# A change to a kernel

A Trainium2 kernel in raw Bass for eight cores. Each change is traced through the code before it is run; then its result is given, and at the end why.

## The inputs

From the reference program:

~~~python
kernel_name = 'mk_seq_preln_d1_jaxref_1024_10f608'
def setup_inputs(seed: int = 0):
    np.random.seed(seed)
    _w = jnp.asarray
    def _L0_attn_setup():
        import jax, jax.numpy as jnp
        import numpy as np
        DIM = 1024
        HEADS = 16
        DHEAD = 64
        INNER = HEADS * DHEAD
        B, N = (1, 2048)
        ROPE_BASE = 10000.0
        LN_EPS = 1e-05
        def rope_tables(seq_len, d, dtype):
            theta = 1.0 / ROPE_BASE ** (jnp.arange(0, d, 2, dtype=dtype) / d)
            pos = jnp.arange(seq_len, dtype=dtype)
            freqs = pos[:, None] * theta[None, :]
            emb = jnp.concatenate([freqs, freqs], axis=-1)
            return (jnp.cos(emb), jnp.sin(emb))
        def apply_rotary(x, cos, sin):
            x1, x2 = (x[..., ::2], x[..., 1::2])
            x_rot = jnp.stack([-x2, x1], axis=-1).reshape(x.shape)
            return x * cos + x_rot * sin
        key = jax.random.key(seed)
        ks = jax.random.split(key, 6)
        x = jax.random.normal(ks[0], (B, N, DIM), dtype=jnp.float32)
        gamma = jnp.ones((DIM,), dtype=jnp.float32)
        Wq = jax.random.normal(ks[1], (DIM, INNER), dtype=jnp.float32) * 0.02
        Wkv = jax.random.normal(ks[2], (DIM, 2 * INNER), dtype=jnp.float32) * 0.02
        W_bilinear = jnp.eye(DHEAD, dtype=jnp.float32)[None] + jax.random.normal(ks[3], (HEADS, DHEAD, DHEAD), dtype=jnp.float32) * 0.02
        Wo = jax.random.normal(ks[4], (INNER, DIM), dtype=jnp.float32) * 0.02
        return {'x': x, 'gamma': gamma, 'Wq': Wq, 'Wkv': Wkv, 'W_bilinear': W_bilinear, 'Wo': Wo}
    _L0_attn_in = _L0_attn_setup()
    def _L0_ffn_setup():
        import jax, jax.numpy as jnp
        import numpy as np
        B, S, D, H, E, K = (4, 1024, 1024, 2048, 8, 2)
        key = jax.random.key(seed)
        ks = jax.random.split(key, 5)
        s = 0.02
        return {'x': jax.random.normal(ks[0], (B, S, D), jnp.float32), 'W1': jax.random.normal(ks[1], (E, H, D), jnp.float32) * s, 'b1': jnp.zeros((E, H), jnp.float32), 'W2': jax.random.normal(ks[2], (E, D, H), jnp.float32) * s, 'b2': jnp.zeros((E, D), jnp.float32), 'Wg': jax.random.normal(ks[3], (E, D), jnp.float32) * s, 'bg': jnp.zeros((E,), jnp.float32)}
    _L0_ffn_in = _L0_ffn_setup()
    _d = {
        "L0_attn_x": _L0_attn_in["x"],
        "L0_attn_gamma": _L0_attn_in["gamma"],
        "L0_attn_Wq": _L0_attn_in["Wq"],
        "L0_attn_Wkv": _L0_attn_in["Wkv"],
        "L0_attn_W_bilinear": _L0_attn_in["W_bilinear"],
        "L0_attn_Wo": _L0_attn_in["Wo"],
        "L0_ffn_W1": _L0_ffn_in["W1"],
        "L0_ffn_b1": _L0_ffn_in["b1"],
        "L0_ffn_W2": _L0_ffn_in["W2"],
        "L0_ffn_b2": _L0_ffn_in["b2"],
        "L0_ffn_Wg": _L0_ffn_in["Wg"],
        "L0_ffn_bg": _L0_ffn_in["bg"],
    }
    _x0 = _d["L0_attn_x"]
    _d["L0_attn_x"] = jax.random.normal(jax.random.fold_in(jax.random.key(seed), 1), (4, 4096, 1024), dtype=_x0.dtype)
    del _x0
    return _d
~~~

## The kernel

This version passes the check below. Parts that the changes do not touch are left out, as marked.

~~~python
import itertools
import numpy as np
import ml_dtypes
from contextlib import ExitStack
import concourse.bass as bass
import concourse.mybir as mybir
from concourse.bass_utils import run_bass_kernel_spmd
F32 = mybir.dt.float32
BF16 = mybir.dt.bfloat16
U32 = mybir.dt.uint32
AF = mybir.ActivationFunctionType
ALU = mybir.AluOpType
AX = mybir.AxisListType
SEQ = 4096
OWN = 2048
D = 1024
H = 16
DH = 64
NPAIR = 8
HID = 2048
NEXP = 8
EPS = 1e-5
SHIFT = 40.0
CAP = 640
NJ = CAP // 128
HC = CAP // 2
NY = 4
XW = D + 8
NP = 7
VT = 384
NR = 6
KB = 1024
GUESS = 1593424000.0
SBUF_BYTES = 207 * 1024
class Arena:
    def __init__(self, nc, st):
        self.words = SBUF_BYTES // 4
        self.t = st.enter_context(nc.sbuf_tensor("arena", [128, self.words], F32))
        self.off = 0
        self.marks = []
    def _alloc(self, bytes_pp):
        off = (self.off + 63) // 64 * 64
        assert off + bytes_pp <= SBUF_BYTES, f"arena overflow: {off}+{bytes_pp}"
        self.off = off + bytes_pp
        return off
    def f32(self, cols, rows=128):
        off = self._alloc(cols * 4)
        return self.t[0:rows, off // 4: off // 4 + cols]
    def bf16(self, cols, rows=128):
        off = self._alloc(cols * 2 + (cols * 2) % 4)
        nw = (cols * 2 + 3) // 4
        return self.t[0:rows, off // 4: off // 4 + nw].bitcast(BF16)[:, 0:cols]
    def u32(self, cols):
        return self.f32(cols).bitcast(U32)
    def mark(self):
        self.marks.append(self.off)
    def reset(self):
        self.off = self.marks.pop()
class Sems:
    def __init__(self, nc, st):
        self.nc, self.st, self.of = nc, st, {}
    def __getitem__(self, name):
        if name not in self.of:
            self.of[name] = self.st.enter_context(self.nc.semaphore("s_" + name))
        return self.of[name]
def build_nc():
    nc = bass.Bass("TRN2", target_bir_lowering=False)
    dt = nc.dram_tensor
    x_roll = dt("x_roll", [SEQ, D], F32, kind="ExternalInput").ap()
# ... lines 70 to 91 left out
    aod = dt("aod", [7, 128, OWN], BF16).ap()
    out = dt("out", [OWN + CAP, D], F32, kind="ExternalOutput").ap()
    with ExitStack() as st:
        S = Sems(nc, st)
        A = Arena(nc, st)
        PB = st.enter_context(nc.psum_tensor("PB", [128, 4096], F32))
# ... lines 98 to 148 left out
        A.off = base
        r_wo = A.bf16(8 * D)
        r_x = [A.f32(D) for _ in range(NR)]
        f_tT = [A.bf16(D), c_wbt]
        assert A.off <= base + 43 * KB
        A.off = base + 131 * KB
# ... lines 155 to 174 left out
        A.off = base + 135 * KB
        a_aoT = A.bf16(8 * OWN)
# ... lines 177 to 180 left out
        A.off = base + 99 * KB
        f_w1 = [A.bf16(8 * HID), None]
        A.off = base + 49 * KB
        f_w2 = [A.bf16(16 * D), None]
        A.off = base + 135 * KB
        f_w1[1] = A.bf16(8 * HID)
        f_w2[1] = A.bf16(16 * D)
        A.off = p_off
# ... lines 189 to 191 left out
        A.off = k1_off
        n_x += [A.f32(D) for _ in range(2)]
        A.off = v1_off
        n_x += [A.f32(D) for _ in range(6)]
        assert A.off <= v1_end
        def ones_of(g):
            return a_v[g].rearrange("p (b f) -> p b f", f=192)[:, :, 64:128]
        def values_of(g, i):
            return a_v[g][:, 2 * i * VT:(2 * i + 2) * VT].rearrange(
                "p (b k f) -> p b k f", k=3, f=64)[:, :, 0:3:2, :]
        BEHIND, LAST = 7, 40
# ... lines 203 to 221 left out
        def units_of(q):
            if q == 0:
# ... lines 224 to 228 left out
                return
            v0 = 0 if q % 2 else 8
            v = [("v", v0 + c) for c in range(8 if q < 7 else 0)]
            yield from (("q", 0), ("q", 1), ("s", 0), ("q", 2), ("s", 1), ("b", 0), ("q", 3),
                        ("s", 2), ("b", 1), ("k", 0), ("s", 3), ("b", 2), ("k", 1), ("r", 0),
                        ("b", 3))
            for c in range(2, 8):
# ... lines 236 to 241 left out
                yield "r", c - 1
            yield from v[6:8] if q < 7 else (("w", 8),)
            yield "r", 7
            yield "w", 7
            yield "n", 1
            yield "w", 5
            yield "t", 0
            yield "w", 6
            yield "z", 0
        def units_of_end():
            for i in range(8):
                yield "o", i
            for c in range(3):
                m, n = 4 * c, 8 * c
                o = [("o", n + 8 + k) for k in range(8)]
                for k in range(3):
                    yield from (("l", n + 2 * k), o[k], ("l", n + 2 * k + 1), ("w", 2))
                yield from (("l", n + 6), ("w", 3), ("l", n + 7), ("e", m), ("e", m + 1), o[3],
                            ("e", m + 2), ("e", m + 3), ("a", m), ("a", m + 1), ("x", m),
                            ("a", m + 2), ("a", m + 3))
                if c:
                    yield "p", c - 1
                yield from (("x", m + 1), ("w", 2), ("g", m), ("x", m + 2), ("w", 2),
                            ("g", m + 1), o[4], ("x", m + 3), o[5], ("g", m + 2), o[6],
                            ("g", m + 3), o[7])
            for i in range(24, 32):
                yield "l", i
            yield from (("e", 12), ("e", 13), ("e", 14), ("e", 15), ("a", 12), ("a", 13),
                        ("x", 12), ("a", 14), ("a", 15), ("x", 13), ("p", 2), ("g", 12),
                        ("x", 14), ("g", 13), ("x", 15), ("g", 14), ("g", 15), ("p", 3))
        unit_no, raw_no, raw_of, turn_no, last_n = {}, {}, {}, {}, {}
        for q in range(NPAIR):
            for kind, i in units_of(q):
                if kind not in "rsw":
                    unit_no[q, kind, i] = len(unit_no)
                if kind in "kq":
                    raw_of[len(raw_no)] = (q, kind, i)
# ... lines 279 to 281 left out
                if kind == "n":
                    last_n[q] = i
        for kind, i in units_of_end():
            if kind not in "wea":
                unit_no[8, kind, i] = len(unit_no)
        UNITS = len(unit_no)
        evac, n_fe, n_fx = {}, 0, 0
        for (q, kind, i), u in unit_no.items():
            if kind == "x":
                n_fx += 1
                evac[u] = "fx", n_fx
            else:
                n_fe += 1
                evac[u] = "fe", n_fe
        def emptied(e, q, kind, i):
            sem, count = evac[unit_no[q, kind, i]]
            e.wait_ge(S[sem], count)
        FILLED = [off for off in range(6, 128) if off % 32 not in (1, 2, 3)]
        FILLED_END = [off for off in range(24, 128) if off % 32 not in (1, 2, 3)]
        COST = {"o": 1.0, "l": 1.0, "x": 0.7, "g": 0.4, "w": 1.0, "p": 2.0, "e": 0.2, "a": 0.2}
        def pieces_in(kind, i):
            return {"k": 8, "q": 8, "v": 8, "o": 7, "x": 4, "g": 4, "w": i}.get(kind, 1)
        def pieces_of(q):
            for kind, i in units_of(q) if q < 8 else units_of_end():
                for piece in range(pieces_in(kind, i)):
                    yield kind, i, piece, piece == pieces_in(kind, i) - 1
        def piece_count(q):
            return sum(1 for _ in pieces_of(q))
        def pieces_due(q, off):
            if off not in FILLED:
                return 0
            n, span, at = piece_count(q), len(FILLED), FILLED.index(off)
            return (at + 1) * n // span - at * n // span
        def group_of(q):
            return (q + 1) // 2
        def piece_pe(e, q, kind, i, piece, last):
            if kind in "rswea":
                return
            u = unit_no[q, kind, i]
            bank = pb[6 + u % 2]
            if piece == 0 and u >= 2:
                sem, count = evac[u - 2]
                e.wait_ge(S[sem], count)
            if q == 8:
                r = end_piece_pe(e, kind, i, piece, bank)
            elif kind in "kq":
                w = a_wk if kind == "k" else a_wq
                if piece == 0 and i == 0:
                    e.wait_ge(S["wsc"], 2 * q + 2)
                if piece == 0 and q == 0:
                    e.wait_ge(S["xt"], 4 * i + 4)
                r = e.matmul(bank, w[:, piece * 128:(piece + 1) * 128],
                             a_xnT[:, piece, i * 512:(i + 1) * 512],
                             start=(piece == 0), stop=(piece == 7))
            elif kind == "v":
                g = group_of(q)
                tile = 2 * i + piece // 4
                if piece == 0 and i in (0, 8):
                    e.wait_ge(S["wvs"], g + 1)
                for d in (piece % 4 * 2, piece % 4 * 2 + 1):
                    r = e.matmul(bank[:, (tile % 2) * 256:(tile % 2 + 1) * 256],
                                 a_xnT[:, d, tile * 128:(tile + 1) * 128],
                                 a_wv[:, d * 256:(d + 1) * 256],
                                 start=(d == 0), stop=(d == 7))
            elif kind == "b":
                e.wait_ge(S["qr"], 4 * q + i + 1)
                e.wait_ge(S["wbs"], 1)
                for hp in range(2):
                    r = e.matmul(bank[hp * 64:hp * 64 + 64, :],
                                 c_wbt[hp * 64:hp * 64 + 64,
                                       (2 * q + hp) * 64:(2 * q + hp + 1) * 64],
                                 a_qr[i % 2][hp * 64:hp * 64 + 64, :], start=True, stop=True)
            elif kind == "n":
                if i < 2:
                    e.wait_ge(S["sqk"], 8 * q + 4 * i + 4)
                else:
                    e.wait_ge(S["sqq"], 4 * q + 4)
                for c in range(4):
                    r = e.matmul(bank[32 * c:32 * c + 32, :], c_ones128b[:, 0:32],
                                 (a_sqq if i == 2 else a_sqk)[c], start=True, stop=True)
            elif kind == "t":
                e.wait_ge(S["km"], q + 1)
                e.transpose(bank[0:1, 0:128], s_nm[:, 3:4], c_identf)
                r = e.transpose(bank[0:1, 128:256], s_nm[:, 2:3], c_identf)
            else:
                e.wait_ge(S["bch"], 10 * q + 10)
                r = e.matmul(bank[:, 0:1], c_onesrow, s_bv[0:1, 10:11], start=True, stop=True)
            if last:
                r.then_inc(S["fu"], 1)
        def weights_dve(e, q):
            gam = c_gamma.unsqueeze(2).broadcast_to((128, 8, 128))
# ... lines 373 to 383 left out
        def unit_dve(e, q, kind, i):
# ... lines 385 to 391 left out
            bank = pb[6 + u % 2]
            e.wait_ge(S["fu"], u + 1)
            if kind in "kq":
                n = raw_no[q, kind, i]
# ... lines 396 to 412 left out
            elif kind == "b":
# ... lines 414 to 417 left out
                if q:
                    e.wait_ge(S["fu"], unit_no[q - 1, "n", 2] + 1)
                e.tensor_tensor(out=a_sqq[i], in0=a_qT[q % 2][:, toks], in1=a_qT[q % 2][:, toks],
                                op=ALU.mult).then_inc(S["sqq"], 1)
            elif kind == "n":
                if q:
                    e.wait_ge(S["fu"], unit_no[q - 1, "t", 0] + 1)
                e.tensor_reduce(s_nm[:, i:i + 1], bank, axis=AX.X, op=ALU.max).then_inc(S["fe"], 1)
                if i == last_n[q]:
# ... lines 427 to 433 left out
        def turn_dve(e, q, kind, i, toks):
# ... lines 435 to 441 left out
            if kind == "r":
# ... lines 443 to 447 left out
                if i >= 4:
                    e.wait_ge(S["fu"], unit_no[q, "n", 0] + 1)
                elif q:
                    e.wait_ge(S["fu"], unit_no[q - 1, "n", 1] + 1)
                e.tensor_tensor(out=a_sqk[i % 4], in0=a_kT[q % 2][:, toks],
                                in1=a_kT[q % 2][:, toks], op=ALU.mult).then_inc(S["sqk"], 1)
            else:
                if 4 * q + i >= 2:
                    pq, pi = (4 * q + i - 2) // 4, (4 * q + i - 2) % 4
                    e.wait_ge(S["fu"], unit_no[pq, "b", pi] + 1)
                e.tensor_tensor(out=a_qr[i % 2], in0=a_t1[n % 3], in1=a_sw[n % 3],
                                op=ALU.add).then_inc(S["qr"], 1)
        def swap_dma(e, q, kind, i):
            n, u = raw_no[q, kind, i], unit_no[q, kind, i]
            e.wait_ge(S["fe"], u + 1)
            if n >= 3:
                pq, pk, pi = raw_of[n - 3]
                if pk == "k":
                    e.wait_ge(S["kt"], 8 * pq + pi + 1)
                else:
                    e.wait_ge(S["qr"], 4 * pq + pi + 1)
            even, odd, _ = swap_sems(n)
            e.dma_start(out=a_sw[n % 3][0:128:2, :], in_=a_raw[n % 3][1:128:2, :]).then_inc(
                even, 16)
            e.dma_start(out=a_sw[n % 3][1:128:2, :], in_=a_raw[n % 3][0:128:2, :]).then_inc(
                odd, 16)
        def swap_sems(n):
            if n < 12:
                return S[f"swe{n % 3}"], S[f"swo{n % 3}"], 16 * (n // 3 + 1)
            return S[f"spe{n % 3}"], S[f"spo{n % 3}"], 16 * (n // 3 - 3)
        def swapped(e, n):
            even, odd, count = swap_sems(n)
            e.wait_ge(even, count)
            e.wait_ge(odd, count)
        tok4 = f_ix.rearrange("p (m e) -> p m e", e=8)
        mx3 = f_mx.rearrange("p (m e) -> p m e", e=8)
        def by_tile(ap):
            return ap.rearrange("p (m e) -> p m e", e=8)
        def over8(ap4):
            return ap4.unsqueeze(2).broadcast_to((128, 4, 8))
        def end_piece_pe(e, kind, i, piece, bank):
            m, oh = i // 2, i % 2
            if kind == "o":
                if i == 0 and piece == 0:
                    e.wait_ge(S["wo"], 16)
                    e.wait_ge(S["aol"], 16 * 7)
                if i == 24 and piece == 0:
                    e.wait_ge(S["quo"], 28)
# ... lines 496 to 536 left out
        def end_unit_dve(e, kind, i):
# ... lines 538 to 549 left out
            if kind == "o":
                m, oh = i // 2, i % 2
                half = r_x[m % NR][:, oh * 512:(oh + 1) * 512]
                if oh == 0:
                    e.wait_ge(S[f"rx{m % NR}"], 16 * (m // NR + 1))
                e.wait_ge(S["fu"], u + 1)
                e.tensor_tensor(out=half, in0=half, in1=bank, op=ALU.add).then_inc(S["fe"], 1)
            elif kind == "l":
                m, oh = i // 2, i % 2
                half = r_x[m % NR][:, oh * 512:(oh + 1) * 512]
                emptied(e, 8, "o", i)
                e.wait_ge(S["fu"], u + 1)
                e.tensor_tensor(out=half, in0=half, in1=bank, op=ALU.add).then_inc(S["fe"], 1)
                emptied(e, 8, "l", i)
# ... lines 564 to 572 left out
            elif kind == "g":
                sl = slice(i * 8, (i + 1) * 8)
                e.wait_ge(S["fu"], u + 1)
                e.tensor_tensor(out=f_lg[:, sl], in0=bank[:, 0:8], in1=c_bg,
                                op=ALU.add).then_inc(S["fe"], 1)
# ... lines 578 to 583 left out
            else:
                e.wait_ge(S["fu"], u + 1)
                if i == 3:
                    e.tensor_reduce(f_cnt[:, 0:1], bank[:, 32:40], axis=AX.X,
# ... lines 588 to 623 left out
        def apply_end_dve(e, m):
            e.wait_ge(S["lrt"], 12 * (m // 4) + 12)
            k = m % 4
            e.tensor_scalar(out=f_xr[:, m, 0:D], in0=r_x[m % NR],
                            scalar1=f_mv[m // 4 % 2][:, 2 * k:2 * k + 1],
                            scalar2=f_rt[5][:, k:k + 1], op0=ALU.subtract,
                            op1=ALU.mult).then_inc(S["lap"], 1)
# ... lines 631 to 676 left out
        def turned_act(e, m):
            u = unit_no[8, "x", m]
            e.wait_ge(S["fu"], u + 1)
            if m >= 2:
                e.wait_ge(S["fu"], unit_no[8, "g", m - 2] + 1)
            e.activation(out=f_tT[m % 2], in_=pb[6 + u % 2].bitcast(BF16),
                         func=AF.Copy).then_inc(S["fx"], 1)
        def weight_act(e, g):
            e.wait_ge(S["gdl"], g + 1)
            e.activation(out=f_dl[:, 4 * g:4 * g + 4], in_=f_dl[:, 4 * g:4 * g + 4],
                         func=AF.Exp).then_inc(S["gex"], 1)
        def shift_dve(e, q, u, bank):
            def v(k):
                return s_bv[0:1, k:k + 1]
# ... lines 691 to 714 left out
        NX = 9
        def norm_dve(e, t):
            st = n_st[t % 4]
            e.wait_ge(S[f"x{t % NX}"], 16 * (t // NX + 1))
            e.bn_stats(st[:, 0:6], n_x[t % NX][:, 0:512])
            e.bn_stats(st[:, 6:12], n_x[t % NX][:, 512:1024]).then_inc(S["nst"], 1)
            e.wait_ge(S["nst"], t + 1)
            if t >= 8 and t % 2 == 0:
                e.wait_ge(S["nsq"], t // 2 - 3)
            e.bn_aggr(n_mv[t // 2 % 4][:, t % 2 * 2:t % 2 * 2 + 2], st).then_inc(S["nag"], 1)
        def root_act(e, g):
            e.wait_ge(S["nag"], 2 * g + 2)
            if g >= 4:
                e.wait_ge(S["nnb"], g - 3)
            e.activation(out=n_rs[g % 4][:, 0:2], in_=n_mv[g % 4][:, 1:4:2], func=AF.Sqrt,
                         scale=1.0 + EPS, bias=c_eps2).then_inc(S["nsq"], 1)
        def scale_dve(e, g):
            rs = n_rs[g % 4]
            e.wait_ge(S["nsq"], g + 1)
            if g >= 4:
                e.wait_ge(S["ap"], 2 * g - 6)
            e.reciprocal(rs[:, 2:4], rs[:, 0:2]).then_inc(S["nrc"], 1)
            e.wait_ge(S["nrc"], g + 1)
            e.scalar_tensor_tensor(out=rs[:, 4:6], in0=n_mv[g % 4][:, 0:3:2], scalar=-1.0,
                                   in1=rs[:, 2:4], op0=ALU.mult, op1=ALU.mult).then_inc(
                                       S["nnb"], 1)
        def apply_act(e, t):
            rs, k = n_rs[t // 2 % 4], t % 2
            e.wait_ge(S["nnb"], t // 2 + 1)
            if t >= 4:
                e.wait_ge(S["nlt"], t - 3)
            e.activation(out=n_xn[t % 4], in_=n_x[t % NX], func=AF.Identity,
                         scale=rs[:, 2 + k:3 + k], bias=rs[:, 4 + k:5 + k]).then_inc(S["ap"], 1)
        def keep_act(e, t):
            e.wait_ge(S["nlt"], t + 1)
            e.activation(out=a_xnT[:, :, t * 128:(t + 1) * 128],
                         in_=PB[:, (t % 4) * 512:(t % 4 + 1) * 512].bitcast(BF16).rearrange(
                             "p (d c) -> p d c", d=8), func=AF.Copy).then_inc(S["xt"], 1)
        def lift_pe(e, t):
            e.wait_ge(S["ap"], t + 1)
            if t >= 4:
                e.wait_ge(S["xt"], t - 3)
            for d in range(8):
                r = e.transpose(
                    PB[:, (t % 4) * 512:(t % 4 + 1) * 512].bitcast(BF16)[:, d * 128:(d + 1) * 128],
                    n_xn[t % 4][:, d * 128:(d + 1) * 128], c_ident)
            r.then_inc(S["nlt"], 1)
# ... lines 762 to 774 left out
        def first_values_act(e, j):
            e.wait_ge(S["v0"], j + 1)
            if j == 0:
                e.wait_ge(S["ones"], 1)
            e.activation(out=values_of(0, j), in_=pb[4 + j % 2].rearrange(
                "p (b k f) -> p b k f", k=2, f=64), func=AF.Copy).then_inc(S["v0e"], 1)
# ... lines 781 to 831 left out
        def begin_sp(e):
            for t in range(32):
                if t >= NX:
                    e.wait_ge(S["ap"], t - NX + 1)
                e.dma_start(out=n_x[t % NX], in_=x_roll[t * 128:(t + 1) * 128, :]).then_inc(
                    S[f"x{t % NX}"], 16)
        def begin_pool(e):
            for t in range(LAST):
                for kind, i in units_with(t):
                    if kind in "kq":
                        swap_dma(e, 0, kind, i)
# ... lines 843 to 855 left out
        NCS = 9
        def weights_pool(e, q):
            if q:
                e.wait_ge(S["fu"], unit_no[q - 1, "q", 3] + 1)
            e.dma_start(out=a_wq.rearrange("p (d f) -> p d f", d=8),
                        in_=wq[:, q * 128:(q + 1) * 128].rearrange(
                            "(d p) f -> p d f", p=128)).then_inc(S["wq"], 16)
            if q:
                e.wait_ge(S["fu"], unit_no[q - 1, "k", 7] + 1)
            e.dma_start(out=a_wk.rearrange("p (d f) -> p d f", d=8),
                        in_=wkv[:, q * 128:(q + 1) * 128].rearrange(
                            "(d p) f -> p d f", p=128)).then_inc(S["wk"], 16)
            g = group_of(q)
            if q % 2 and q < 7 or q == 0:
                if g >= 2:
                    e.wait_ge(S["fu"], unit_no[2 * g - 2, "v", 15] + 1)
                elif g == 1:
                    e.wait_ge(S["v0"], 16)
# ... lines 874 to 876 left out
        def late(j):
            return 5 + j * 28 // 31
        def scores_pe(e, n):
# ... lines 880 to 882 left out
            if n % 128 == 0:
                e.wait_ge(S["fe"], unit_no[p, "b", 3] + 1)
                e.wait_ge(S["kt"], 8 * p + 8)
            for hp in range(2):
# ... lines 887 to 891 left out
        def values_pe(e, n):
# ... lines 893 to 896 left out
            elif n % 256 == 0:
                e.wait_ge(S["fe"], unit_no[p, "v", 15] + 1)
            for hp in range(2):
                if js == 0 and n:
                    e.wait_ge(S["aev"], 2 * (n // 32 - 1) + hp + 1)
                v0 = js * VT + p % 2 * 192 + hp * 64
                r = e.matmul(pb[4 + hp], a_v[p // 2 % 2][:, v0:v0 + 128],
                             a_p[n % NP][:, hp * 512:(hp + 1) * 512],
                             start=(js == 0), stop=(js == 31))
            r.then_inc(S["av"], 1)
        def values_at(s):
            for c in (s // 32 - 1, s // 32):
                for j in range(32):
                    if c >= 0 and c < 32 and c * 32 + late(j) == s:
                        yield c * 32 + j
        def filling(p):
            fill = pieces_of(p + 1)
            if p < 7:
                return [list(itertools.islice(fill, pieces_due(p + 1, off)))
                        for off in range(128)], list(fill)
            steps, cost, room = [[] for _ in range(128)], 0.0, 0.0
            for off in FILLED_END:
                room += 3.6
                while cost < room:
                    steps[off].append(next(fill))
                    cost += COST[steps[off][-1][0]]
            return steps, list(fill)
        def attn_pe(e):
            for p in range(NPAIR):
                steps, left = filling(p)
                for off in range(128):
                    n = p * 128 + off
                    scores_pe(e, n)
                    for k in values_at(n):
                        values_pe(e, k)
                    for piece in steps[off]:
                        piece_pe(e, p + 1, *piece)
            for n in (1024, 1025):
                for k in values_at(n):
                    values_pe(e, k)
            for piece in left:
                piece_pe(e, 8, *piece)
        def after_step(steps):
            todo = [[] for _ in range(128 + 8)]
            for off in range(128):
                for kind, i, piece, last in steps[off]:
                    if last and kind == "x":
                        todo[off + 1].append(("x", i))
                    if last and kind == "g" and i % 4 == 3:
                        todo[off + 5].append(("p", i // 4))
            return todo[:128], [a for later in todo[128:] for a in later]
        def attn_act(e):
            e.preload_act_table(AF.Exp)
            steps, left = filling(7)
            after, late_ones = after_step(steps)
            for n in range(1024):
                p = n // 128
                if n % 128 == 0:
                    e.wait_ge(S["fe"], unit_no[p, "z", 0] + 1)
                e.wait_ge(S["sim"], n + 1)
                if n >= NP:
                    e.wait_ge(S["av"], n - NP + 1)
                e.activation(out=a_p[n % NP], in_=PB[:, (n % 2) * 1024:(n % 2 + 1) * 1024],
                             func=AF.Exp, bias=s_bias[:, p:p + 1]).then_inc(S["exp"], 1)
                if p == 7:
                    for kind, i in after[n % 128]:
                        (turned_act if kind == "x" else weight_act)(e, i)
            for kind, i in late_ones:
                (turned_act if kind == "x" else weight_act)(e, i)
            for kind, i, piece, last in left:
                if last and kind == "x":
                    turned_act(e, i)
                if last and kind == "g" and i % 4 == 3:
                    weight_act(e, i // 4)
        def divide_at(c):
            return (1, 7, 12, 17, 22) if c < 28 else (1, 3, 4, 5, 6)
        def divide_dve(e, c, k):
            p, qc = c // 4, c % 4
# ... lines 975 to 988 left out
            if c >= 27:
                dst = a_aoT[:, p * OWN + qc * 512:p * OWN + (qc + 1) * 512]
                if c == 27:
                    e.wait_ge(S["fu"], unit_no[7, "z", 0] + 1)
            else:
                dst = a_ao[c % 2]
                if c >= 2:
# ... lines 996 to 998 left out
        def attn_dve(e):
            for p in range(NPAIR):
                if p < 7:
                    weights_dve(e, p + 1)
                else:
                    e.wait_ge(S["fu"], unit_no[7, "z", 0] + 1)
                    e.tensor_copy(f_tail[:, :, 0].bitcast(U32), c_tok).then_inc(S["gtok"], 1)
                steps, left = filling(p)
                for off in range(128):
                    n = p * 128 + off
                    c = n // 32 - 1
                    if c >= 0 and n % 32 in divide_at(c):
                        divide_dve(e, c, divide_at(c).index(n % 32))
                    for kind, i, piece, last in steps[off]:
                        if last and p < 7:
                            unit_dve(e, p + 1, kind, i)
                        elif last:
                            end_unit_dve(e, kind, i)
            rest = [(kind, i) for kind, i, piece, last in left if last]
            early = [k for k, (kind, i) in enumerate(rest) if kind == "l" and i >= 24][0]
            for kind, i in rest[:early]:
                end_unit_dve(e, kind, i)
            for k in range(5):
                divide_dve(e, 31, k)
            for kind, i in rest[early:]:
                end_unit_dve(e, kind, i)
        def attn_sp(e):
            for p in range(7):
                steps, left = filling(p)
                for off in range(128):
                    n = p * 128 + off
                    if n >= 32 and n % 32 == 25:
                        c = n // 32 - 1
                        e.wait_ge(S["quo"], c + 1)
                        e.dma_start(out=aod[c // 4][:, c % 4 * 512:(c % 4 + 1) * 512],
                                    in_=a_ao[c % 2]).then_inc(S[f"ao{c % 2}"], 16)
                    for kind, i, piece, last in steps[off]:
                        if last and kind in "kq":
                            swap_dma(e, p + 1, kind, i)
            e.wait_ge(S["fu"], unit_no[7, "z", 0] + 1)
            e.wait_ge(S["ao0"], 16 * 14)
            e.wait_ge(S["ao1"], 16 * 13)
            for p in range(7):
                n = OWN if p < 6 else 3 * 512
                e.dma_start(out=a_aoT[:, p * OWN:p * OWN + n], in_=aod[p][:, 0:n]).then_inc(
                    S["aol"], 16)
                if p < NR:
                    e.dma_start(out=r_x[p], in_=x_roll[p * 128:(p + 1) * 128, :]).then_inc(
                        S[f"rx{p}"], 16)
            for m in range(16):
                emptied(e, 8, "l", 2 * m + 1)
                e.dma_start(out=out[m * 128:(m + 1) * 128, :], in_=r_x[m % NR]).then_inc(
                    S[f"ow{m % NR}"], 16)
                if m + NR < 16:
                    e.wait_ge(S["lap"], m + 1)
                    e.wait_ge(S[f"ow{m % NR}"], 16 * (m // NR + 1))
                    e.dma_start(out=r_x[m % NR], in_=x_roll[(m + NR) * 128:(m + NR + 1) * 128, :]
                                ).then_inc(S[f"rx{m % NR}"], 16)
        def stored(e):
            for b in range(NR):
                e.wait_ge(S[f"ow{b}"], 16 * ((16 + NR - 1 - b) // NR))
        def end_pool(e):
            e.wait_ge(S["fu"], unit_no[7, "n", 1] + 1)
            e.dma_start(out=r_wo, in_=wo[:]).then_inc(S["wo"], 16)
            e.wait_ge(S["av"], 7 * 128)
            e.dma_start(out=f_w1[0], in_=w1t[0]).then_inc(S["wa1"], 16)
            e.wait_ge(S["fill"], 16 * NEXP)
            e.wait_ge(S["gtok"], 1)
            for g in range(4):
                if g == 3:
                    e.wait_ge(S["av"], 1024)
                    e.dma_start(out=f_w2[0], in_=w2t[0]).then_inc(S["wa2"], 16)
                e.wait_ge(S["lap"], 4 * (g + 1))
                e.wait_ge(S["gw"], 4 * (g + 1))
                e.wait_ge(S["gdu"], 2 * (g + 1))
                for m in range(4 * g, 4 * g + 4):
                    for k in range(2):
                        e.indirect_dma_start(
                            out=xbuf[:], out_offset=bass.IndirectOffsetOnAxis(
                                ap=f_du[k][:, m:m + 1], axis=0),
                            in_=xr_w[:, m * XW // 2:(m + 1) * XW // 2],
                            in_offset=None).then_inc(S["sc"], 16)
        with nc.Block("attn") as blk:
            def sp(e):
                begin_sp(e)
                attn_sp(e)
            def pool(e):
                e.dma_start(out=c_wbt, in_=wbt2[:]).then_inc(S["wbt"], 16)
                weights_pool(e, 0)
                e.dma_start(out=c_wg, in_=wgt[:]).then_inc(S["cwg"], 16)
                begin_pool(e)
                for q in range(1, NPAIR):
                    weights_pool(e, q)
                    e.wait_ge(S["fu"], unit_no[q - 1, "n", 1] + 1)
                    for ex in ((q,) if q < 7 else (7, 0)):
                        e.dma_start(out=xbuf[ex * OWN:ex * OWN + CAP, :],
                                    in_=blank[:]).then_inc(S["fill"], 16)
                end_pool(e)
            def act(e):
                begin_act(e)
                attn_act(e)
            def pe(e):
                begin_pe(e)
                attn_pe(e)
            def dve(e):
                begin_dve(e)
                attn_dve(e)
# ... lines 1106 to 1110 left out
        A.off = base
# ... lines 1112 to 1116 left out
        A.off = base + 81 * KB
# ... lines 1118 to 1126 left out
        A.off = base
        g_res = [A.f32(D) for _ in range(12)]
        A.off = base + 81 * KB
# ... lines 1130 to 1132 left out
        A.off = base + 135 * KB
        g_lnT = A.bf16(8 * OWN)
        g_hT = A.bf16(16 * 512)
        g_b2 = [A.f32(D) for _ in range(2)]
        g_t = A.f32(D)
        assert A.off <= SBUF_BYTES, A.off
        def slots_sp(e):
            e.wait_ge(S["sc"], 16 * 32)
            for ex in range(NEXP):
                if ex:
                    e.wait_ge(S["xtr"], NJ * ex)
                    e.wait_ge(S["wsel"], ex)
                e.dma_start(out=f_rows.rearrange("p (j f) -> p j f", f=XW // 2),
                            in_=xbuf[ex * OWN:ex * OWN + CAP, :].rearrange(
                                "(j p) f -> p j f", p=128)).then_inc(S["rows"], 16)
                if ex >= 2:
                    e.wait_ge(S["ya"], 2 * NJ * (ex - 1))
                for oh in range(2):
                    e.dma_start(out=f_b2[ex % 2][oh],
                                in_=b2[ex:ex + 1, oh * 512:(oh + 1) * 512].broadcast_to(
                                    (128, 512))).then_inc(S[f"b2{ex % 2}"], 16)
        def uses(b, n):
            return (n + NY - 1 - b) // NY
        def slots_pool(e):
            e.wait_ge(S["fu"], UNITS)
            e.dma_start(out=f_w1[1], in_=w1t[1]).then_inc(S["wb1"], 16)
            e.wait_ge(S["sc"], 16 * 32)
            e.dma_start(out=f_w2[1], in_=w2t[1]).then_inc(S["wb2"], 16)
            for ex in range(NEXP):
                if ex + 2 < NEXP:
                    e.wait_ge(S["hmm"], 32 * (ex + 1))
                    e.dma_start(out=f_w1[ex % 2], in_=w1t[ex + 2]).then_inc(
                        S["wa1" if ex % 2 == 0 else "wb1"], 16)
                for j in range(NJ):
                    k = ex * NJ + j
                    e.wait_ge(S["yb"], k + 1)
                    if j == 0:
                        for b in range(NY):
                            e.wait_ge(S[f"ysc{b}"], 16 * uses(b, k))
                        if ex == 0:
                            stored(e)
                    e.indirect_dma_start(
                        out=out[:], out_offset=bass.IndirectOffsetOnAxis(
                            ap=f_tok[ex % 2][:, j:j + 1], axis=0),
                        in_=f_y[k % NY], in_offset=None,
                        compute_op=ALU.add).then_inc(S[f"ysc{k % NY}"], 16)
                if ex + 2 < NEXP:
                    e.wait_ge(S["ymm"], 2 * NJ * (ex + 1))
                    e.dma_start(out=f_w2[ex % 2], in_=w2t[ex + 2]).then_inc(
                        S["wa2" if ex % 2 == 0 else "wb2"], 16)
            for b in range(NY):
                e.wait_ge(S[f"ysc{b}"], 16 * uses(b, NEXP * NJ))
        def turn_slots_pe(e, ex, j):
            k = ex * NJ + j
            if j == 0:
                e.wait_ge(S["rows"], 16 * (ex + 1))
            if k >= 2:
                e.wait_ge(S["xev"], k - 1)
            for d in range(8):
                r = e.transpose(pbV[k % 2][:, d * 128:(d + 1) * 128],
                                f_rowb[:, j, d * 128:(d + 1) * 128], c_ident)
            r.then_inc(S["xtr"], 1)
        def turn_slots_act(e, ex, j):
            k = ex * NJ + j
            e.wait_ge(S["xtr"], k + 1)
            if j == 0 and ex:
                e.wait_ge(S["hmm"], 32 * ex)
            e.activation(out=f_xT.rearrange("p (d c) -> p d c", d=8)[
                :, :, j * 128:(j + 1) * 128],
                in_=pbV[k % 2].rearrange("p (d c) -> p d c", d=8),
                func=AF.Copy).then_inc(S["xev"], 1)
        def slots_act(e):
# ... lines 1205 to 1207 left out
            for ex in range(NEXP):
                for g in range(2):
                    for hf in range(16):
# ... lines 1211 to 1214 left out
                        e.activation(out=f_hT[:, hf * CAP + g * HC:hf * CAP + (g + 1) * HC],
                                     in_=pb[n % 4][:, 0:HC], func=AF.Relu,
                                     bias=c_b1[:, ex * 16 + hf:ex * 16 + hf + 1]).then_inc(
                                         S["h"], 1)
                for j in range(NJ if ex + 1 < NEXP else 0):
                    turn_slots_act(e, ex + 1, j)
        def slots_pe(e):
# ... lines 1222 to 1224 left out
            for ex in range(NEXP):
                wsem = "wb" if ex % 2 else "wa"
                e.wait_ge(S[wsem + "1"], 16 * (ex // 2 + 1))
                e.wait_ge(S["xev"], NJ * (ex + 1))
# ... lines 1229 to 1241 left out
                for j in range(NJ):
                    e.wait_ge(S["h"], ex * 32 + (16 if (j + 1) * 128 <= HC else 32))
                    for oh in range(2):
                        k = (ex * NJ + j) * 2 + oh
# ... lines 1246 to 1261 left out
        def slots_dve(e):
            stored(e)
            for ex in range(NEXP):
                e.wait_ge(S["rows"], 16 * (ex + 1))
                if ex >= 2:
                    for b in range(NY):
# ... lines 1268 to 1291 left out
        def dense_sp(e):
            stored(e)
            e.wait_ge(S["fu"], UNITS)
            for m in range(16):
                e.dma_start(out=g_res[m], in_=out[m * 128:(m + 1) * 128, :]).then_inc(
# ... lines 1297 to 1309 left out
        def dense_pool(e):
            e.wait_ge(S["sc"], 16 * 32)
            for ex in range(1, NEXP):
                e.wait_ge(S["dh"], ex * 64)
                e.dma_start(out=f_w1[0], in_=w1t[ex]).then_inc(S["dw1"], 16)
                e.wait_ge(S["dyev"], ex * 32)
                e.dma_start(out=f_w2[0], in_=w2t[ex]).then_inc(S["dw2"], 16)
        def dense_act(e):
            for ex in range(NEXP):
                for tc in range(4):
                    for hf in range(16):
                        n = (ex * 4 + tc) * 16 + hf
                        e.wait_ge(S["dhmm"], n + 1)
                        if hf == 0 and n:
                            e.wait_ge(S["dymm"], (ex * 4 + tc) * 8)
                        e.activation(out=g_hT[:, hf * 512:(hf + 1) * 512], in_=pb[hf % 4],
                                     func=AF.Relu,
                                     bias=c_b1[:, ex * 16 + hf:ex * 16 + hf + 1]).then_inc(
                                         S["dh"], 1)
        def dense_pe(e):
            emptied(e, 8, "p", 3)
            e.wait_ge(S["sc"], 16 * 32)
            for m in range(16):
                if m:
# ... lines 1334 to 1414 left out
            def most_tokens(e):
                e.wait_ge(S["flag"], 1)
                return e.value_load(f_flag[0:1, 0:1])
            def sp(e):
                n = most_tokens(e)
                with e.If(n > CAP):
                    dense_sp(e)
                with e.Else():
                    slots_sp(e)
            def pool(e):
                n = most_tokens(e)
                with e.If(n > CAP):
                    dense_pool(e)
                with e.Else():
                    slots_pool(e)
            def act(e):
                n = most_tokens(e)
                with e.If(n > CAP):
                    dense_act(e)
                with e.Else():
                    slots_act(e)
            def pe(e):
                n = most_tokens(e)
                with e.If(n > CAP):
                    dense_pe(e)
                with e.Else():
                    slots_pe(e)
            def dve(e):
                n = most_tokens(e)
                with e.If(n > CAP):
                    dense_dve(e)
                with e.Else():
                    slots_dve(e)
# ... lines 1448 to 1453 left out
def _host_constants():
# ... lines 1455 to 1463 left out
    return dict(costab=bf(cosfm), sintab=bf(sinfm), identb=bf(identb),
# ... lines 1465 to 1467 left out
                iotas=np.tile(np.concatenate([np.arange(8), np.tile(np.arange(8) * OWN, 4)])[
# ... lines 1469 to 1473 left out
def _blank_rows():
    a = np.zeros((CAP, XW // 2), np.float32)
    a[:, D // 2 + 1] = -1.0
    a.view(np.uint32)[:, D // 2] = OWN + np.arange(CAP)
    return a
def make_in_maps(L0_attn_x, L0_attn_gamma, L0_attn_Wq, L0_attn_Wkv, L0_attn_W_bilinear,
                 L0_attn_Wo, L0_ffn_W1, L0_ffn_b1, L0_ffn_W2, L0_ffn_b2, L0_ffn_Wg,
                 L0_ffn_bg):
    C = np.ascontiguousarray
    x = np.asarray(L0_attn_x, dtype=np.float32)
    consts = _host_constants()
    A = np.asarray(L0_attn_W_bilinear, np.float32).transpose(0, 2, 1)
# ... lines 1486 to 1523 left out
_NC_CACHE = {}
def kernel(**inputs):
    if "main" not in _NC_CACHE:
        _NC_CACHE["main"] = build_nc()
    nc = _NC_CACHE["main"]
    in_maps = make_in_maps(**inputs)
    res = run_bass_kernel_spmd(nc, in_maps, core_ids=list(range(8)))
    outp = np.empty((4, SEQ, D), dtype=np.float32)
    for core in range(8):
        s, o = core // 2, core % 2
        outp[s, o * OWN:(o + 1) * OWN] = res.results[core]["out"][0:OWN]
    return outp
~~~

## The check

Each version is built for the chip and then run in the instruction-level simulator with its race detector on. The run must end, and the outputs must be finite and agree with the reference within bounds. A version can fail by a data race, a semaphore race, a deadlock, NaN or inf, wrong values, a read of memory that it has not written, or a refusal by the build. The simulator fills memory that was never written with NaN and refuses most reads of bytes that still belong to an earlier tile. The race detector takes semaphore waits and drains, with what follows from them, as order. Queue order serves between TensorE's matmuls and transposes, except in the row-tile case below; on another engine it does not order a compute instruction's write after an earlier compute instruction's read, whatever the distance. It also counts as data races, when nothing orders them, two engines on one PSUM bank and 32-partition quadrant, reads included; two matmuls from different row tiles of one tiling mode into one bank and quadrant; and two Pool instructions in which different Q7 cores both read or both write the same 16 partitions, the cores being counted from each operand's start partition. A wait on an engine's compute instruction covers its earlier compute instructions. Most reads of SBUF or PSUM bytes last written under another tensor's name are refused, padding included.

## Change 1, to the kernel above

~~~diff
--- before.py
+++ after.py
@@ -257,7 +257,7 @@
                 for k in range(3):
                     yield from (("l", n + 2 * k), o[k], ("l", n + 2 * k + 1), ("w", 2))
                 yield from (("l", n + 6), ("w", 3), ("l", n + 7), ("e", m), ("e", m + 1), o[3],
-                            ("e", m + 2), ("e", m + 3), ("a", m), ("a", m + 1), ("x", m),
+                            ("e", m + 2), ("e", m + 3), ("a", m), ("a", m + 1), ("w", 4), ("x", m),
                             ("a", m + 2), ("a", m + 3))
                 if c:
                     yield "p", c - 1
@@ -297,7 +297,7 @@
             sem, count = evac[unit_no[q, kind, i]]
             e.wait_ge(S[sem], count)
         FILLED = [off for off in range(6, 128) if off % 32 not in (1, 2, 3)]
-        FILLED_END = [off for off in range(24, 128) if off % 32 not in (1, 2, 3)]
+        FILLED_END = [off for off in range(18, 128) if off % 32 not in (1, 2, 3)]
         COST = {"o": 1.0, "l": 1.0, "x": 0.7, "g": 0.4, "w": 1.0, "p": 2.0, "e": 0.2, "a": 0.2}
         def pieces_in(kind, i):
             return {"k": 8, "q": 8, "v": 8, "o": 7, "x": 4, "g": 4, "w": i}.get(kind, 1)
@@ -937,13 +937,13 @@
             for piece in left:
                 piece_pe(e, 8, *piece)
         def after_step(steps):
-            todo = [[] for _ in range(128 + 8)]
+            todo = [[] for _ in range(128 + 10)]
             for off in range(128):
                 for kind, i, piece, last in steps[off]:
                     if last and kind == "x":
                         todo[off + 1].append(("x", i))
                     if last and kind == "g" and i % 4 == 3:
-                        todo[off + 5].append(("p", i // 4))
+                        todo[off + 9].append(("p", i // 4))
             return todo[:128], [a for later in todo[128:] for a in later]
         def attn_act(e):
             e.preload_act_table(AF.Exp)
@@ -1035,16 +1035,20 @@
                     for kind, i, piece, last in steps[off]:
                         if last and kind in "kq":
                             swap_dma(e, p + 1, kind, i)
-            e.wait_ge(S["fu"], unit_no[7, "z", 0] + 1)
+                        if last and p == 6 and kind == "k" and i == 7:
+                            e.wait_ge(S["ao0"], 16 * 12)
+                            e.wait_ge(S["ao1"], 16 * 12)
+                            for k in range(6):
+                                e.dma_start(out=a_aoT[:, k * OWN:(k + 1) * OWN],
+                                            in_=aod[k]).then_inc(S["aol"], 16)
             e.wait_ge(S["ao0"], 16 * 14)
             e.wait_ge(S["ao1"], 16 * 13)
-            for p in range(7):
-                n = OWN if p < 6 else 3 * 512
-                e.dma_start(out=a_aoT[:, p * OWN:p * OWN + n], in_=aod[p][:, 0:n]).then_inc(
-                    S["aol"], 16)
-                if p < NR:
-                    e.dma_start(out=r_x[p], in_=x_roll[p * 128:(p + 1) * 128, :]).then_inc(
-                        S[f"rx{p}"], 16)
+            e.dma_start(out=a_aoT[:, 6 * OWN:6 * OWN + 3 * 512],
+                        in_=aod[6][:, 0:3 * 512]).then_inc(S["aol"], 16)
+            e.wait_ge(S["fu"], unit_no[7, "z", 0] + 1)
+            for m in range(NR):
+                e.dma_start(out=r_x[m], in_=x_roll[m * 128:(m + 1) * 128, :]).then_inc(
+                    S[f"rx{m}"], 16)
             for m in range(16):
                 emptied(e, 8, "l", 2 * m + 1)
                 e.dma_start(out=out[m * 128:(m + 1) * 128, :], in_=r_x[m % NR]).then_inc(
@@ -1061,11 +1065,13 @@
             e.wait_ge(S["fu"], unit_no[7, "n", 1] + 1)
             e.dma_start(out=r_wo, in_=wo[:]).then_inc(S["wo"], 16)
             e.wait_ge(S["av"], 7 * 128)
+            e.wait_ge(S["aol"], 16 * 7)
+            e.wait_ge(S["rx5"], 16)
             e.dma_start(out=f_w1[0], in_=w1t[0]).then_inc(S["wa1"], 16)
             e.wait_ge(S["fill"], 16 * NEXP)
             e.wait_ge(S["gtok"], 1)
             for g in range(4):
-                if g == 3:
+                if g == 2:
                     e.wait_ge(S["av"], 1024)
                     e.dma_start(out=f_w2[0], in_=w2t[0]).then_inc(S["wa2"], 16)
                 e.wait_ge(S["lap"], 4 * (g + 1))
@@ -1155,8 +1161,9 @@
             return (n + NY - 1 - b) // NY
         def slots_pool(e):
             e.wait_ge(S["fu"], UNITS)
+            e.wait_ge(S["sc"], 16 * 32)
+            e.wait_ge(S["rows"], 16)
             e.dma_start(out=f_w1[1], in_=w1t[1]).then_inc(S["wb1"], 16)
-            e.wait_ge(S["sc"], 16 * 32)
             e.dma_start(out=f_w2[1], in_=w2t[1]).then_inc(S["wb2"], 16)
             for ex in range(NEXP):
                 if ex + 2 < NEXP:
~~~

### Trace

1. The diff, in order.
 - `units_of_end`: a filler `("w", 4)` after `("a", m + 1)` for c = 0, 1, 2. It has no unit number.
 - `FILLED_END` starts at 18 instead of 24. This moves every piece of stage 8 in pair 7 on PE, DVE and ACT.
 - `after_step`: `("p", g)` is placed 9 steps later instead of 5, and the list is 138 long.
 - `attn_sp`: six loads `aod[0..5]` -> `a_aoT` move to pair 6, after the swap of unit (7, k, 7), behind `ao0`, `ao1` >= 192. The seventh load now precedes the `z` wait, and the `r_x` loads follow it.
 - `end_pool`: waits on `aol` >= 112 and `rx5` >= 16 before `f_w1[0]`. `f_w2[0]` loads at g == 2.
 - `slots_pool`: `sc` and `rows` are awaited before `f_w1[1]`.

2. Fillers and list length. `piece_pe` returns at once for kinds in "rswea", and `unit_no` skips "wea", so `("w", 4)` changes no unit number or `evac` count. It adds 4.0 of cost per batch, all after the first eight "o" units. The largest index is 127 + 9 = 136, below 138. The later `weight_act` waits `gdl`. Whether a "p" unit waits on `gex` is in a left-out part, but the order on ACT stays g = 0, 1, 2, 3.

3. Can `ao0` >= 192 be met while the store of c = 22 is unfinished? Stores go out at n % 32 == 25: c = 23 at off 25 of pair 6, c = 24 at off 57, c = 25 at off 89, c = 26 at off 121. The store of c = 24 waits `quo` >= 25. Division 24 rewrites `a_ao[0]`, so it must follow the store of c = 22; the lines under `if c >= 2:` are left out. With that wait, 192 on each semaphore means c = 0 to 23 have landed. The last load needs c = 24, 25, 26: `ao0` 14 * 16, `ao1` 13 * 16, matching 14 even and 13 odd chunks. The Trainium skill's DMA page says only the full increment means all data landed, and these waits use full counts.

4. What does `a_aoT` at base + 135 KB (32 KB) overwrite in pair 6? The reads of `a_xnT` for q = 7 are the k and q units, since v is empty. `swap_dma` waits `fe` >= u + 1 for (7, k, 7), which DVE raises after `fu`, so those matmuls are finished. The exact place of the other buffers is in left-out allocations. The load of pair 6 writes columns 6*OWN to 6*OWN + 1535, and division 27 starts at 6*OWN + 1536, so they are disjoint.

5. Pool waits. `aol` receives exactly seven increments of 16, so 112 means all of them. `rx5` gets m = 5 and later m = 11; the second is issued only after `lap` >= 6, which follows DVE's read of the first, so >= 16 is met by the first alone. SP reaches the `r_x` loads after `fu` of (7, z, 0), which needs nothing from Pool behind these waits. No cycle arises here.

6. `f_w2[0]` at g == 2 (base + 49 to 81 KB) still waits `av` >= 1024. Nothing printed before that count waits on `sc`. In `slots_pool`, `rows` >= 16 is raised by SP after its own `sc` wait, and SP's first `rows` load for ex = 0 needs nothing from Pool's slot loop.

7. The new start of `FILLED_END`. Filled offsets from 18: 18 to 31 give 14, 32 is the 15th, 33, 34 and 35 are skipped, 36 is the 16th, 37 the 17th, 38 the 18th. `room` grows by 3.6 each, and `while cost < room` draws pieces.
 - First trip: off 18 draws 4 pieces of ("o", 0), whose wait is `aol` 112; its SP loads depend on chunk 26, divided in pair 6.
 - "o" has 7 pieces at cost 1.0, so units 0 to 7 take 56 pieces.
 - At off 32 room is about 54, so 54 or 55 pieces are out.
 - At off 36 room is 57.6, so pieces up to the 58th are drawn: the end of ("o", 7), then the 57th, ("l", 0), then the first piece of ("o", 8).
 So ("l", 0) stands at off 36. In the earlier version the filled offsets 24 to 31, 32, 36, ... reach their 16th at off 42.

8. What does ("l", 0) need? "o" covers seven pairs, so "l" adds pair 7. For m = 0 these are tokens 0 to 127, chunk c = 7 * 4 + 0 = 28. Its wait is in a left-out part of `end_piece_pe`; by analogy with `if i == 24 ...: e.wait_ge(S["quo"], 28)` for chunk 27, chunk 28 requires `quo` >= 29. Without such a wait, the matmul would read `a_aoT` before DVE wrote it.

9. When does DVE finish chunk 28? In `attn_dve`, c = n // 32 - 1 is 28 for off 32 to 63, and `divide_at(28)` is (1, 3, 4, 5, 6), giving divide steps k = 0..4 at off 33, 35, 36, 37 and 38. The last step is at off 38. SP's use of `quo` >= c + 1 at n % 32 == 25, after the last step at 22, fits an increment at the end of the division.

10. Does the stream order on DVE allow it? At off 36 DVE does `divide_dve(e, 28, 2)`, then `end_unit_dve` for each unit whose last piece is there: ("o", 7) and ("l", 0), as "l" has one piece. The "l" branch does `e.wait_ge(S["fu"], u + 1)` for ("l", 0). Steps 3 and 4 of the division stand at off 37 and 38, behind that wait in DVE's own program.
 - PE at off 36 stops before the matmul of ("l", 0) until `quo` reaches 29, and so does not raise `fu`.
 - DVE at off 36 waits on that `fu`, and so does not reach the steps that raise `quo`.
 - No other engine increments either count. In the earlier version ("l", 0) was at off 42, past 38, and the cycle was open.

11. Could the final write of chunk 28 come by k = 2? The division's inner lines are left out, but it has five steps, and a split in which `a_aoT` is complete after the third would leave two steps with nothing to give this consumer. The values matmuls do not block earlier: `late(31)` = 33 puts the last of chunk 28 at off 33 on PE, before ("l", 0).

12. Weighing. The moved loads, their counts and the Pool waits close on printed lines, except for the left-out lines of the division and the unseen overlays. The shift of six offsets puts the first "l" unit two steps ahead of the division that feeds it, while DVE consumes that unit inside the division. That is a mutual wait of PE and DVE in pair 7, on every schedule. The forecast is a deadlock; what remains uncertain is the left-out placement of the `quo` increment.

Verdict before the run: it deadlocks (chance of passing: 10 in 100).

### Result

The version deadlocked.

~~~text
DeadlockException: Deadlock detected!
simulate(): machine quiescent with 5 timeline(s) still parked — deadlock:
  Core 0: DVE waits for PE, PE waits for DVE.
  The program has branches, so an instruction said to be still to come may never run.
  Core 0: DVE is stuck at I-16427 (EventSemaphore, just before kernel.py:562): s_fu (Sem123) is 224 and must be >= 225. PE I-12554 (Matmult, kernel.py:501) would add 1, but comes 1 instruction after I-12553, where PE is stuck; 91 more instructions would add to it.
  Core 0: PE is stuck at I-12553 (EventSemaphore, just before kernel.py:501): s_quo (Sem119) is 28 and must be >= 29. DVE I-16436 (TensorTensor, kernel.py:998) would add 1, but comes 9 instructions after I-16427, where DVE is stuck; 3 more instructions would add to it.
  Core 0: ACT is stuck at I-3807 (EventSemaphore, just before kernel.py:959): s_sim (Sem170) is 933 and must be >= 934. PE I-12559 (Matmult, kernel.py:887) would add 1, but comes 6 instructions after I-12553, where PE is stuck; 90 more instructions would add to it.
  Core 0: SP is stuck at I-508 (EventSemaphore, just before kernel.py:1054): s_fe (Sem110) is 224 and must be >= 227. DVE I-16428 (TensorTensor, kernel.py:562) would add 1, but comes 1 instruction after I-16427, where DVE is stuck; 75 more instructions would add to it.
  Core 0: PL is stuck at I-679 (EventSemaphore, just after kernel.py:1070): s_lap (Sem131) is 0 and must be >= 4. DVE I-16519 (TensorScalarPtr, kernel.py:627) would add 1, but comes 92 instructions after I-16427, where DVE is stuck; 15 more instructions would add to it.
~~~

## Trying a fix

Step 10 found it: DVE I-16427 awaits `s_fu` 225 for ("l", 0), PE I-12553 awaits `s_quo` 29 from DVE's later I-16436. The early `FILLED_END` also places units 8, 16 and 24 too soon; starting at 22 cures all four.

~~~diff
--- before.py
+++ after.py
@@ -298,5 +298,5 @@
             e.wait_ge(S[sem], count)
         FILLED = [off for off in range(6, 128) if off % 32 not in (1, 2, 3)]
-        FILLED_END = [off for off in range(18, 128) if off % 32 not in (1, 2, 3)]
+        FILLED_END = [off for off in range(22, 128) if off % 32 not in (1, 2, 3)]
         COST = {"o": 1.0, "l": 1.0, "x": 0.7, "g": 0.4, "w": 1.0, "p": 2.0, "e": 0.2, "a": 0.2}
         def pieces_in(kind, i):
~~~

Stream costs before "l" units 0, 8, 16 and 24 are 56, 156.2, 258.4 and 360.6. From 22 they are drawn at offsets 40, 71 and 102, against last divisions at 38, 70 and 102; DVE divides first at equal offsets. Total room 349.2 leaves unit 24 in `left`, after which `early` is right. A start of 21 would give 101. ("g", 11) now falls into `left`, where ACT handles it. Unseen overlays of the moved loads remain the risk. Chance of passing: 80 in 100.

The patched version passed the check.

The run confirms that a start at 22 clears the message and that the moved loads pass; the patched version was not run on a chip. It cures the fault. It gives up four of the six offsets of the earlier start. That units 8, 16 and 24 would also block at the places that a start of 18 gives them rests on left-out waits, likely like unit 0's; the failing run stopped before them. A filler ahead of ("l", 0) is another place to mend.

## Why change 1 failed

The deciding rule comes from the code: each engine runs its program in order, so DVE closes a cycle when it waits for a PE unit before its own last step that this unit needs. Before the change the start at 24 put the first "l" units of the batches at off 42, 72 and 102, none ahead of its division. The Trainium skill's page on debugging hangs lists unsatisfiable semaphore waits as a cause, so a chip would hang too (not run).

The trace in hindsight. The forecast was right. Step 7 found the offset, and step 10 decided it. Step 8 took `quo` >= 29 by analogy, and step 11 guessed that the increment comes with the last division step; both rested on left-out lines. The message settles the count of 29 and puts the increment on DVE, behind its wait. The overlays left open in step 4 were not settled by the failing run; the check of the patched version, which keeps the moved loads, reported no fault in them. The trace followed only ("l", 0); the same arithmetic for the later batches was left to the try.

To carry over. When a change moves where filler work starts in a schedule shared by two engines, recompute the first offset of each unit that needs another engine's result, in every batch, and compare it with the offset of that engine's last producing step in its own program order. The order closes a cycle where the producing engine waits for that unit before this step.
